# A change to a kernel

A Trainium2 kernel in raw Bass. Each change is traced through the code before it is run; then its result is given, and at the end why.

## The inputs

From the reference program:

~~~python
kernel_name = 'mk_sandwich_d2_jaxref_r8_92eb59'
~~~

The reference program's inputs, by name, type and shape:

~~~text
L0_attn_resid: float32 [4, 512, 128]
L0_attn_W_Q: float32 [32, 128, 32]
L0_attn_W_K: float32 [32, 128, 32]
L0_attn_W_V: float32 [256, 128, 1]
L0_attn_W_O: float32 [256, 1, 128]
L0_attn_b_Q: float32 [32, 32]
L0_attn_b_K: float32 [32, 32]
L0_attn_b_V: float32 [256, 1]
L0_attn_virtual_k: float32 [16, 32, 32]
L0_attn_virtual_v: float32 [16, 256, 1]
L0_ffn_wqkv: float32 [2, 128, 1536]
L0_ffn_q_scale: float32 [2, 64]
L0_ffn_k_scale: float32 [2, 64]
L0_ffn_wo: float32 [2, 512, 128]
L0_ffn_ln_g: float32 [2, 128]
L0_ffn_ln_b: float32 [2, 128]
L0_ffn_w1: float32 [2, 128, 682]
L0_ffn_b1: float32 [2, 682]
L0_ffn_w2: float32 [2, 341, 128]
L0_ffn_b2: float32 [2, 128]
L1_attn_gamma: float32 [128]
L1_attn_beta: float32 [128]
L1_attn_Wq: float32 [128, 128]
L1_attn_Wk: float32 [128, 128]
L1_attn_Wv: float32 [128, 128]
L1_attn_Wr: float32 [128, 128]
L1_attn_u_bias: float32 [16, 8]
L1_attn_v_bias: float32 [16, 8]
L1_attn_Wo: float32 [128, 128]
L1_attn_bo: float32 [128]
L1_attn_rel_pos_emb: float32 [1251, 128]
L1_ffn_w_gate: int32 [384, 128]
L1_ffn_w_up: int32 [384, 128]
L1_ffn_w_down: int32 [128, 384]
~~~

## The kernel

This version passes the check below. Parts that the changes do not touch are left out, as marked.

~~~python
from contextlib import ExitStack
import numpy as np
import concourse.bass as bass
from concourse import mybir
ALU = mybir.AluOpType
ACT = mybir.ActivationFunctionType
AX = mybir.AxisListType
F32 = mybir.dt.float32
F32R = mybir.dt.float32r
BF16 = mybir.dt.bfloat16
I32 = mybir.dt.int32
P = 128
B, N, D = 4, 512, 128
NT = N // P
TT = B * NT
EPS = 1e-5
BIG = -1e30
AH, AD, AR, AV = 32, 32, 8, 16
# ... lines 19 to 23 left out
class Chain:
    def __init__(self, eng, sem):
        self.eng, self.sem, self.n = eng, sem, 0
    def add(self, ins):
        self.n += 1
        ins.then_inc(self.sem, 1)
    def wait(self):
        self.eng.wait_ge(self.sem, self.n)
    def step(self, ins):
        self.add(ins)
        self.wait()
class Store:
    def __init__(self, nc, ctx, tag):
        self.nc, self.ctx, self.tag = nc, ctx, tag
    def sb(self, name, shape, dt=F32):
        return self.ctx.enter_context(self.nc.sbuf_tensor(f"{self.tag}_{name}", shape, dt))
    def sem(self, name):
        return self.ctx.enter_context(self.nc.semaphore(f"{self.tag}_{name}"))
    def sems(self, *names):
        return [self.sem(n) for n in names]
def clear(nc, sems):
    nums = sorted(s.num for s in sems)
    starts = [n for n in nums if n - 1 not in nums]
    ends = [n + 1 for n in nums if n + 1 not in nums]
    for first, end in zip(starts, ends):
        nc.all_engine_barrier(sems_to_clear=range(first, end))
def causal_attention(nc, X, zd, sd, ps, c, d):
    with ExitStack() as ctx:
# ... lines 52 to 57 left out
        bias = s.sb("bias", [P, 2, 4])
        vk = s.sb("vk", [P, 2, AV])
        mask = s.sb("mask", [P, N + AV])
        with ExitStack() as ctx0:
            s0 = Store(nc, ctx0, "a0")
# ... lines 63 to 66 left out
            st = s0.sb("st", [P, TT, 6])
            mv = s0.sb("mv", [P, TT, 2])
            rstd = s0.sb("rstd", [P, TT])
# ... lines 70 to 74 left out
                def _(sp):
                    sp.dma_start(X[:], d["x"].rearrange("b (t p) d -> p (b t) d", p=P)).then_inc(x_in, 16)
                    sp.dma_start(wv[:], d["a_wv"]).then_inc(w_in, 16)
                    sp.dma_start(bv[:], d["a_bv"]).then_inc(w_in, 16)
                    sp.dma_start(mask[:], d["a_mask"]).then_inc(m_in, 16)
                    sp.dma_start(own[:], d["a_own"]).then_inc(m_in, 16)
                    for b in range(B):
                        sp.dma_start(V[P - AV:P, b, NT - 1, :], d["a_vv"]).then_inc(vv_in, 16)
                    sp.wait_ge(m_in, 32)
                    sp.wait_ge(vv_in, 16 * B)
                @block.gpsimd
                def _(pool):
                    nc.gpsimd.memset(x0[:], 0.0).then_inc(zeroed, 1)
                    pool.wait_ge(stats_done, 1)
                    nc.gpsimd.tensor_tensor(rstd[:], mv[:, :, 1], c["mhalf"][:, 0:TT], ALU.pow).then_inc(pow_done, 1)
# ... lines 90 to 120 left out
                def _(pe):
                    for t in range(TT):
                        pe.wait_ge(xn_done, t + 1)
                        if t >= 4:
                            pe.wait_ge(xt_used, t - 3)
                        nc.tensor.transpose(ps[:, t % 4, 0:P], xn[:, t % 2, :], c["ident"][:]).then_inc(xt_done, 1)
                    pe.wait_ge(w_in, 32)
                    pe.wait_ge(xt_used, TT)
                    pe.wait_ge(x0_done, B)
                    for n in range(TT + B):
                        if n >= 2:
                            pe.wait_ge(v_done, n - 1 if n - 2 < TT else TT + GH * (n - 1 - TT))
                        if n < TT:
                            r = P - AV if n % NT == NT - 1 else P
                            nc.tensor.matmul(ps[0:r, 4 + n % 2, 0:AH * AR], xnT[:, P * n + AV:P * n + AV + r], wv[:],
                                             start=True, stop=True).then_inc(v_ready, 1)
                        else:
                            lhs = x0[:, n - TT].rearrange("p h k -> p (h k)")
                            nc.tensor.matmul(ps[:, 4 + n % 2, 0:AH * AR], lhs, wv[:],
                                             start=True, stop=True).then_inc(v_ready, 1)
                @block.scalar
                def _(act):
                    act.wait_ge(zeroed, 1)
                    for t in range(TT):
                        act.wait_ge(xt_done, t + 1)
                        if t % NT == 0:
                            first = ps[:, t % 4, 0:AV].rearrange("p (o k) -> p o k", o=1).to_broadcast([P, GH, AV])
                            nc.scalar.copy(x0[:, t // NT, :, 0:AV], first).then_inc(x0_done, 1)
                        nc.scalar.copy(xnT[:, P * t:P * t + P], ps[:, t % 4, 0:P]).then_inc(xt_used, 1)
            clear(nc, names)
        attention_groups(nc, s, zd, sd, ps, c, d, xnT, V, V0, own, W, bias, vk, mask)
def attention_groups(nc, s, zd, sd, ps, c, d, xnT, V, V0, own, W, bias, vk, mask):
# ... lines 153 to 157 left out
    SCALE = AD ** -0.5
# ... lines 159 to 172 left out
    tab = s.sb("tab", [P, 2, N])
# ... lines 174 to 178 left out
    w_in, z_out = (w0, w1), (z0, z1)
    bounce = [[nc.dram_tensor(f"bounce{k}{m}", (2, P, KN), F32, kind="Internal").ap() for m in range(4)] for k in range(2)]
    stk = [s.sems(f"stk{k}0", f"stk{k}1") for k in range(2)]
    STK = 16 * 2 * 4
    PJ, O, SA, SC, TB = 0, 1, 2, 4, 5
    S_of = {3: 0, 2: 528, 1: 1024, 0: 1296}
    S = ps[:, SA:SC + 1, :].rearrange("p a n -> p (a n)")
# ... lines 186 to 190 left out
    filled = lambda st: STK * (st // 2 + 1)
    loaded = lambda st: 48 * (st // 4 + 1)
    with nc.Block() as block:
        @block.sync
        def _(sp):
# ... lines 196 to 203 left out
            def stack(st, m):
                i, k = m // 2, 4 * st + m
                width_ = (N, KN)[m % 2]
                dst, halves = ((Qst, (qh, ql)), (Kst, (kh, kl)))[m % 2]
# ... lines 208 to 216 left out
            def store(bb):
                g, b = bb // B, bb % B
                sp.wait_ge(z_ev, bb + 1)
                for h in range(GH):
                    r = GH * AR * g + AR * h
                    sp.dma_start(zd[b, r:r + AR, :], zs[SW * h:SW * h + AR, bb % 2, :]).then_inc(z_out[bb % 2], 16)
# ... lines 223 to 225 left out
            sp.dma_start(tab[:], d["a_tab"]).then_inc(tab_in, 16)
# ... lines 227 to 242 left out
        def _(pool):
            def add_pair(st, m):
# ... lines 245 to 247 left out
                nc.gpsimd.tensor_tensor(half, half, rot[:, 2 * (m % 2) + 1, :], ALU.add).then_inc(added, 1)
# ... lines 249 to 280 left out
        def _(pe):
            def project(st, n):
# ... lines 283 to 286 left out
                if st % 2 == 0 and n == 0:
                    pe.wait_ge(w_in[buf(st)], loaded(st))
                nc.tensor.matmul(ps[:, PJ, :], W[:, buf(st), n % 4, :], xnT[:, b * N:(b + 1) * N], start=True, stop=True)\
                    .then_inc(pj_ready, 1)
            def scores(u, part):
# ... lines 292 to 294 left out
                if h == 0 and part == 0:
                    pe.wait_ge(stk[st % 2][i], filled(st))
# ... lines 297 to 363 left out
        def _(v):
            def rotate_half(st, n):
# ... lines 366 to 369 left out
                nc.vector.scalar_tensor_tensor(rot[:, n % 4, :], ps[:, PJ, :], bias[:, buf(st), n % 4:n % 4 + 1], tab[:, n % 2, :],
                                               ALU.add, ALU.mult).then_inc(stt_done, 1)
            def maxima(u, part):
# ... lines 373 to 376 left out
                for qt in PARTS[part][1]:
                    w = width(qt)
                    nc.vector.tensor_tensor_reduce(
                        out=Pm[:, u % 2, qt, 0:w], in0=S[:, S_of[qt]:S_of[qt] + w], in1=mask[:, N + AV - w:N + AV],
                        scale=-SCALE, scalar=-BIG, op0=ALU.add, op1=ALU.min, accum_out=nm[:, u % 2, qt:qt + 1]).then_inc(nm_ready, 1)
# ... lines 382 to 392 left out
            def group_values(bb):
# ... lines 394 to 396 left out
                nc.vector.tensor_copy(
                    Vm[:, bb % 2].rearrange("p t (h x) -> p t h x", h=GH)[:, :, :, 0:AR],
                    V[:, b, :, g * GH * AR:(g + 1) * GH * AR].rearrange("p t (h r) -> p t h r", h=GH)).then_inc(vm_done, 1)
                nc.vector.tensor_tensor(V0m[:, bb % 2, :].rearrange("p (h x) -> p h x", h=GH)[:, :, 0:AR],
                                        V0[:, b, g, :].rearrange("p (o r) -> p o r", o=1).to_broadcast([P, GH, AR]),
                                        own[:].rearrange("p (h o) -> p h o", o=1).to_broadcast([P, GH, AR]),
                                        ALU.mult).then_inc(vm_done, 1)
# ... lines 404 to 409 left out
            v.wait_ge(w_in[0], 48)
# ... lines 411 to 413 left out
            for k in range(2):
                nc.vector.memset(Vm[:, k].rearrange("p t (h x) -> p t h x", h=GH)[:, :, :, AR:AR + 1], 1.0).then_inc(ones_done, 1)
                nc.vector.tensor_copy(V0m[:, k].rearrange("p (h x) -> p h x", h=GH)[:, :, AR], own[:]).then_inc(ones_done, 1)
# ... lines 417 to 432 left out
        def _(act):
            def split_hi(st, m):
# ... lines 435 to 439 left out
                if m % 2:
                    if st % 2 == 0:
                        act.wait_ge(w_in[buf(st)], loaded(st))
                    nc.scalar.copy(kh[:, m // 2, N:KN], vk[:, buf(st), :])
                nc.scalar.copy(hi[:, m // 2, 0:N], rot[:, 2 * (m % 2), :]).then_inc(hi_done, 1)
            def exps(u):
                for part, tiles in PARTS:
                    act.wait_ge(nm_ready, 4 * u + 2 * part + 2)
                    for qt in tiles:
                        row = Pm[:, u % 2, qt, 0:width(qt)]
                        nc.scalar.activation(row, row, ACT.Exp, scale=-1.0, bias=nm[:, u % 2, qt:qt + 1]).then_inc(exp_done, 1)
# ... lines 451 to 458 left out
                split_hi(0, m)
            for k in range(UNITS + 1):
                if k < UNITS:
                    exps(k)
                if k >= 1:
                    evacuate(k - 1)
                if k % 2 == 1 and k < UNITS and k // U + 1 < STEPS:
                    split_hi(k // U + 1, k % U // 2)
    clear(nc, [*names, *stk[0], *stk[1]])
def rope_tables():
    freq = (np.float32(10000.0) ** (np.arange(AD // 2, dtype=np.float32) / np.float32(AD / 2))).astype(np.float32)
    freq = np.concatenate([freq, freq])
    ang = (np.arange(N, dtype=np.float32)[:, None] / freq[None, :]).astype(np.float32)
    sign = np.where(np.arange(AD) < AD // 2, -1.0, 1.0)
    cos, sin = np.cos(ang).T, np.sin(ang).T * sign[:, None]
    t = np.stack([cos, sin], axis=1)
    return np.tile(t, (GH, 1, 1)).astype(np.float32)
def by_group(w):
    w = w.reshape(AG, GH, w.shape[1], w.shape[2]).transpose(0, 2, 1, 3)
    return w.reshape(AG, w.shape[1], -1)
def swap(w):
    return np.roll(w, w.shape[-1] // 2, axis=-1)
def arrays_of(i):
    a = {"x": i["L0_attn_resid"]}
    wq, wk, bq, bk = i["L0_attn_W_Q"], i["L0_attn_W_K"], i["L0_attn_b_Q"], i["L0_attn_b_K"]
    a["a_w"] = np.stack([by_group(w) for w in (wq, swap(wq), wk, swap(wk))], axis=2)
    a["a_b"] = np.stack([by_group(b[:, None, :])[:, 0] for b in (bq, swap(bq), bk, swap(bk))], axis=2)
    a["a_vk"] = by_group(i["L0_attn_virtual_k"].transpose(1, 0, 2)).reshape(AG, AV, P).transpose(0, 2, 1)
    a["a_vv"] = i["L0_attn_virtual_v"].reshape(AV, AH * AR)
# ... lines 488 to 570 stand in the diff
        self.mv = s.sb(name + "_mv", [P, NT, 2])
        self.rstd = s.sb(name + "_rstd", [P, NT])
        self.out = s.sb(name + "_out", [P, NT, D])
    def variance(self, nc, link, x, eps):
        for t in range(NT):
            link.add(nc.vector.bn_stats(self.st[:, t, :], x[:, t, :]))
        link.wait()
        for t in range(NT):
            link.add(nc.vector.bn_aggr(self.mv[:, t, :], self.st[:, t, :]))
        link.wait()
        return nc.vector.tensor_scalar(self.mv[:, :, 1], self.mv[:, :, 1], eps, None, ALU.add)
    def power(self, nc, c):
        return nc.gpsimd.tensor_tensor(self.rstd[:], self.mv[:, :, 1], c["mhalf"][:, 0:NT], ALU.pow)
    def apply(self, nc, link, out, x):
        for t in range(NT):
            link.add(nc.vector.tensor_scalar(out[:, t, :], x[:, t, :], self.mv[:, t, 0:1], self.rstd[:, t:t + 1],
                                             ALU.subtract, ALU.mult))
        link.wait()
FL, FH, FD = 2, 8, 64
FI = FH * FD
FW = 64
HID = int(D * 4 * 2 / 3)
HP = FH // 2
HC = 3
# ... lines 595 to 601 stand in the diff
            "wqkv": s.sb("wqkv", [P, FL, 3 * FI]), "wo": s.sb("wo", [P, FL, 4, D]), "w1": s.sb("w1", [P, FL, 2, HW]),
            "w2": s.sb("w2", [P, FL, HC, D]), "b1": s.sb("b1", [P, FL, 2, HC]), "lgb": s.sb("lgb", [P, FL, 2]),
            "tab": s.sb("tab", [P, FL, 2, 2, NT, FD]), "band": s.sb("band", [P, 2, P]),
            "xb": s.sb("xb", [P, TT, D]), "hT": s.sb("hT", [P, B, N + 1]), "kT": s.sb("kT", [P, HP, B, FW + N]),
            "Vb": s.sb("Vb", [P, 4, FH, FE]), "Vs": s.sb("Vs", [P, 8, FH, FE]), "HT": s.sb("HT", [P, 2, HC, 2 * P]),
# ... lines 607 to 661 stand in the diff
        self.x = self.b * NT + self.t
        self.pair = n // 2
def local_items(nc, s, X, ps, c, tt):
    ITEMS = FL * TT
    PAIRS = ITEMS // 2
    SLOTS = ITEMS + 9
    wqkv, wo, w1, w2, b1, lgb, tab, band = (tt[k] for k in ("wqkv", "wo", "w1", "w2", "b1", "lgb", "tab", "band"))
    xb, hT, kT, Vb, Vs, HT, none = (tt[k] for k in ("xb", "hT", "kT", "Vb", "Vs", "HT", "none"))
    SQ = s.sb("SQ", [P, 2, 2 * FI])
    R1 = s.sb("R1", [P, 2, 2 * FI])
    R2 = s.sb("R2", [P, 2, 2 * FI])
    ss = s.sb("ss", [P, 2, 2 * FH])
    rr = s.sb("rr", [P, 4, 2 * FH])
    qT = s.sb("qT", [P, 2, HP, P])
    Sm = s.sb("Sm", [P, 2, FH, P])
    nb = s.sb("nb", [P, 2, FH])
    PT = s.sb("PT", [P, 2, FH, P])
    rs = s.sb("rs", [P, 2, 2, HP])
    on = s.sb("on", [P, 2, FI])
    oT = s.sb("oT", [P, 2, 4, P])
    hs = s.sb("hs", [P, 8, D])
    st = s.sb("st", [P, 4, 6])
    mv = s.sb("mv", [P, 4, 2])
    rstd = s.sb("rstd", [P, 4])
    hn = s.sb("hn", [P, 4, D])
    hT2 = s.sb("hT2", [P, 2, 2 * P])
    G = s.sb("G", [P, 2, 2 * P])
    fst = s.sb("fst", [P, 2, 6])
    fmv = s.sb("fmv", [P, 2, 2])
    frstd = s.sb("frstd", [P, 2])
    fo = s.sb("fo", [P, 2, D])
    names = (x_tr, hT_ev, qk_ready, v_ready, sq_done, v_ev, rope_done, add_done, sq_used, ss_done, rr_done, kmul_done,
             qkT_ready, qT_ev, kT_ev, s_ready, sm_done, exp_done, pt_ready, pt_ev, pv_done, on_done, oT_ready, oT_ev,
             y_ready, resid_done, var_done, pow_done, hn_done, hn_tr, hn_ev, up_ready, gelu_done, h_done, y2_ready, r2_done,
             fin_var, fin_pow, fin_done, link_) = s.sems(
# ... lines 697 to 700 left out
    vs_in = s.sems("vs0", "vs1", "vs2", "vs3")
    hs_in = s.sems("hs0", "hs1", "hs2", "hs3")
# ... lines 703 to 706 left out
    both = ps[:, Q:K + 1, :].rearrange("p a n -> p (a n)")
# ... lines 708 to 714 left out
    with nc.Block() as block:
        @block.sync
        def _(sp):
            def spread_values(i):
# ... lines 719 to 722 left out
                sp.dma_start(Vs[FW:P, n % 8], Vb[0:FW, n % 4]).then_inc(vs_in[n % 4], 16)
                if i.t < NT - 1:
                    sp.dma_start(Vs[0:FW, (n + 4) % 8], Vb[FW:P, n % 4]).then_inc(vs_in[n % 4], 16)
            def shift(i):
# ... lines 727 to 731 left out
                sp.dma_start(hs[1:P, n % 8, FW:D], xb[0:P - 1, i.x, FW:D]).then_inc(landed, 16)
                sp.dma_start(hs[:, n % 8, 0:FW], xb[:, i.x, 0:FW]).then_inc(landed, 16)
                if i.t == 0:
                    sp.dma_start(hs[0:1, n % 8, FW:D], none[:]).then_inc(landed, 16)
                if i.t < NT - 1:
                    sp.dma_start(hs[0:1, (n + 4) % 8, FW:D], xb[P - 1:P, i.x, FW:D]).then_inc(landed, 16)
# ... lines 738 to 743 left out
        def _(pe):
            def turn_x(i):
# ... lines 746 to 749 left out
                if ups_before(i.n):
                    pe.wait_ge(h_done, HC * ups_before(i.n))
                if i.l:
                    pe.wait_ge(r2_done, (i.n - TT) // 2 + 1)
                nc.tensor.transpose(ps[:, V, 0:P], xb[:, i.x, :], c["ident"][:]).then_inc(x_tr, 1)
# ... lines 755 to 796 left out
            def values(i, slot):
# ... lines 798 to 803 left out
                if ups_before(slot + 1):
                    pe.wait_ge(h_done, HC * ups_before(slot + 1))
# ... lines 806 to 820 left out
            def out_product(i):
                n = i.n
                pe.wait_ge(oT_ev, n + 1)
                for j in range(4):
                    ins = nc.tensor.matmul(ps[:, O0, 0:D], oT[:, n % 2, j, :], wo[:, i.l, j, :], start=(j == 0), stop=(j == 3))
                ins.then_inc(y_ready, 1)
# ... lines 827 to 832 left out
            def up(p, k, n):
                l = 2 * p // TT
                if k == 0:
# ... lines 836 to 838 left out
                    if p:
                        pe.wait_ge(h_done, HC * p)
# ... lines 841 to 843 left out
                else:
                    pe.wait_ge(h_done, HC * p + 1)
# ... lines 846 to 849 left out
            def down(p, n):
                l = 2 * p // TT
                pe.wait_ge(h_done, HC * (p + 1))
# ... lines 853 to 890 left out
        def _(act):
            def take_x(i):
                act.wait_ge(x_tr, i.n + 1)
                at = P * i.t
                nc.scalar.copy(hT[0:FW, i.b, at:at + P], ps[0:FW, V, 0:P]).then_inc(hT_ev, 1)
                nc.scalar.copy(hT[FW:D, i.b, at + 1:at + 1 + P], ps[FW:D, V, 0:P]).then_inc(hT_ev, 1)
# ... lines 897 to 902 left out
            def take_v(i):
# ... lines 904 to 908 left out
                nc.scalar.copy(Vb[:, n % 4, :, 0:FD], ps[:, V, :].rearrange("p (h e) -> p h e", e=FD)).then_inc(v_ev, 1)
            def take_h(p):
                l = 2 * p // TT
                act.wait_ge(hn_tr, p + 1)
                nc.scalar.activation(hT2[:, p % 2, :], ps[:, V, 0:2 * P], ACT.Identity, scale=lgb[:, l, 0:1],
                                     bias=lgb[:, l, 1:2]).then_inc(hn_ev, 1)
            def take_out(i):
                n = i.n
                act.wait_ge(oT_ready, n + 1)
                if n >= 2:
                    act.wait_ge(y_ready, n - 1)
                nc.scalar.copy(oT[:, n % 2].rearrange("p j n -> p (j n)"), ps[:, T, :]).then_inc(oT_ev, 1)
            def take_qk(i):
# ... lines 922 to 925 left out
                nc.scalar.copy(kT[:, :, i.b, at:at + P], ps[:, S1, :].rearrange("p (h n) -> p h n", n=P)).then_inc(kT_ev, 1)
# ... lines 927 to 933 left out
            def exps(i):
                n = i.n
                for h in range(FH):
                    act.wait_ge(sm_done, FH * n + h + 1)
                    row = Sm[:, n % 2, h, :]
# ... lines 939 to 971 left out
        def _(pool):
            def add(i):
                n = i.n
                pool.wait_ge(rope_done, 3 * n + 3)
                nc.gpsimd.tensor_tensor(R1[:, n % 2], R1[:, n % 2], R2[:, n % 2], ALU.add).then_inc(add_done, 1)
# ... lines 977 to 981 left out
                nc.gpsimd.tensor_tensor(rr[:, n % 4, :], ss[:, n % 2, :], c["mhalf"][:, 0:2 * FH], ALU.pow).then_inc(rr_done, 1)
# ... lines 983 to 987 left out
                nc.gpsimd.tensor_tensor(rstd[:, n % 4:n % 4 + 1], mv[:, n % 4, 1:2], c["mhalf"][:, 0:1], ALU.pow).then_inc(pow_done, 1)
            def last_deviation(p):
                pool.wait_ge(fin_var, p - PAIRS // 2 + 1)
                nc.gpsimd.tensor_tensor(frstd[:], fmv[:, :, 1], c["mhalf"][:, 0:2], ALU.pow).then_inc(fin_pow, 1)
# ... lines 992 to 1001 left out
        def _(v):
            link = Chain(v, link_)
# ... lines 1004 to 1033 left out
            def mask(i):
# ... lines 1035 to 1039 left out
                for h in range(FH):
                    hp, z = h // 2, h % 2
                    nc.vector.tensor_tensor_reduce(
                        out=Sm[:, n % 2, h, :], in0=ps[:, S0 + z, P * hp:P * hp + P], in1=band[:, min(i.t, 1), :],
                        scale=rr[:, n % 4, h:h + 1], scalar=-BIG, op0=ALU.add, op1=ALU.min,
# ... lines 1045 to 1054 left out
            def residual(i):
                v.wait_ge(y_ready, i.n + 1)
                nc.vector.tensor_tensor(xb[:, i.x, :], xb[:, i.x, :], ps[:, O0, 0:D], ALU.add).then_inc(resid_done, 1)
# ... lines 1058 to 1132 left out
def xpos_tables():
# ... lines 1134 to 1138 left out
    base = ((half + 0.4 * FD) / (1.4 * FD)).astype(np.float32)
    power = ((t - N // 2) / float(FW // 2)).astype(np.float32)
    scale = (base[None, :] ** power[:, None]).astype(np.float32)
    scale = np.concatenate([scale, scale], axis=-1)
# ... lines 1143 to 1151 left out
def rows(v):
# ... lines 1153 to 1157 left out
def arrays_of_layers(i):
    qs, ks = i["L0_ffn_q_scale"], i["L0_ffn_k_scale"]
    w2 = chunked(i["L0_ffn_w2"].transpose(0, 2, 1))
# ... lines 1161 to 1172 left out
RH, RD = 16, 8
# ... lines 1174 to 1177 left out
def relative_attention(nc, X, ps, c, d):
    with ExitStack() as ctx:
# ... lines 1180 to 1185 left out
        wo = s.sb("wo", [P, D])
        bo = s.sb("bo", [P, D])
        hm = s.sb("hm", [P, RG])
        sel = s.sb("sel", [RH, P])
# ... lines 1190 to 1192 left out
def make_rows(nc, s, X, ps, c, d, QU, QV, K, R, V, wo, bo, hm, sel):
# ... lines 1194 to 1202 left out
    with nc.Block() as block:
        @block.sync
        def _(sp):
            for dst, src in ((w, "r_w"), (gb, "r_gb"), (uv, "r_uv"), (emb, "r_emb"), (wo, "r_wo"), (bo, "r_bo"), (hm, "r_hm"),
                             (sel, "r_sel")):
                sp.dma_start(dst[:], d[src]).then_inc(w_in, 16)
            sp.wait_ge(w_in, 128)
        @block.gpsimd
        def _(pool):
            for k in range(2 * B):
                pool.wait_ge(var_, k + 1)
                (n1, n2)[k % 2].power(nc, c).then_inc(pow_, 1)
# ... lines 1215 to 1239 left out
        def _(act):
            act.wait_ge(r_ready, 1)
            nc.scalar.copy(R[:], ps[:, 6:8, :].rearrange("p a n -> p (a n)")).then_inc(r_ev, 1)
            for b in range(B):
                act.wait_ge(tr, b + 1)
                if b >= 2:
                    act.wait_ge(p_ready, 3 * (b - 1))
                nc.scalar.activation(xT[:, b % 2, :], ps[:, bank(b), :], ACT.Identity, scale=gb[:, 0:1], bias=gb[:, 1:2])\
                    .then_inc(xT_done, 1)
                act.wait_ge(p_ready, 3 * b + 3)
                nc.scalar.copy(V[:, b].rearrange("p t n -> p (t n)"), ps[:, bank(b) + 3, :]).then_inc(v_ev, 1)
        @block.vector
        def _(v):
            link = Chain(v, link_)
            def norms(b):
                xs = X[:, b * NT:b * NT + NT, :]
# ... lines 1256 to 1276 left out
def relative_heads(nc, s, X, ps, c, QU, QV, K, R, V, wo, bo, hm, sel):
# ... lines 1278 to 1282 left out
    BUFS, SCRATCH = 3, 6
# ... lines 1284 to 1293 left out
    sums = s.sb("sums", [P, 2, NT, RH])
# ... lines 1295 to 1298 left out
    nrm = Norm(s, "n")
# ... lines 1300 to 1307 left out
    SCALE = RD ** -0.5
    at = lambda n: (n // (QUAD * RG), n // QUAD % RG, n // RG % NT, n % RG)
# ... lines 1310 to 1312 left out
    with nc.Block() as block:
        @block.sync
        def _(sp):
            for k in range(PAIRS + 1):
                if k < PAIRS:
                    sp.wait_ge(bd_ev, 4 * (k + 1))
                    if k >= SCRATCH:
                        sp.wait_ge(rd[k % SCRATCH], 16 * (k // SCRATCH))
                    sp.dma_start(spill[k % SCRATCH].rearrange("t p n -> p t n"), BD[:, k % BUFS]).then_inc(wr[k % BUFS], 16)
                if k >= 1:
                    m = k - 1
                    sp.wait_ge(wr[m % BUFS], 16 * (m // BUFS + 1))
                    if m >= SCRATCH:
                        sp.wait_ge(t_ready, 2 * (m - SCRATCH + 1))
                    a = spill[m % SCRATCH]
                    skew = bass.AP(tensor=a.tensor, offset=P - 1, ap=[[BW - 1, P], [P * BW, 2], [1, N]])
                    sp.dma_start(Sx[:, m % SCRATCH], skew).then_inc(rd[m % SCRATCH], 16)
            for k in range(SCRATCH):
                sp.wait_ge(rd[k], 16 * len(range(k, PAIRS, SCRATCH)))
        @block.gpsimd
        def _(pool):
            nc.gpsimd.memset(Vm[:], 0.0).then_inc(zeroed, 1)
            for b in range(B):
                pool.wait_ge(var_, b + 1)
                nrm.power(nc, c).then_inc(pow_, 1)
        @block.tensor
        def _(pe):
            def relative(n, half, k):
# ... lines 1341 to 1345 left out
                rows = slice(32 * g, 32 * g + 32)
# ... lines 1347 to 1349 left out
            def content(n, half):
# ... lines 1351 to 1355 left out
                rows, cols = slice(32 * g, 32 * g + 32), slice(N // 2 * half, N // 2 * half + N // 2)
# ... lines 1357 to 1412 left out
        def _(act):
# ... lines 1414 to 1421 left out
            def exps(n):
                b, r, lt, g = at(n)
                act.wait_ge(sx_done, n + 1)
                row = Sx[:, n // 2 % SCRATCH, n % 2, :]
                h = RG * g + r
                nc.scalar.activation(row, row, ACT.Exp, scale=-1.0, bias=nb[:, n % 8:n % 8 + 1],
                                     accum_out=sums[:, b % 2, lt, h:h + 1]).then_inc(exp_done, 1)
# ... lines 1429 to 1450 left out
        def _(v):
            link = Chain(v, link_)
            def mask(dst, src, quad, done, free, per):
                if quad >= 2:
                    v.wait_ge(free, per * (quad - 1))
                nc.vector.tensor_scalar(dst[:, quad % 2, :], src[:, quad // RG, :], hm[:, quad % RG:quad % RG + 1], None,
                                        ALU.mult).then_inc(done, 1)
            def add(n):
                m = n // 2
                v.wait_ge(ac_ready, n + 1)
                v.wait_ge(rd[m % SCRATCH], 16 * (m // SCRATCH + 1))
                if n >= 8:
                    v.wait_ge(exp_done, n - 7)
                row = Sx[:, m % SCRATCH, n % 2, :]
                nc.vector.tensor_tensor_reduce(out=row, in0=ps[:, AC + n % 2, :], in1=row, scale=-SCALE, scalar=-BIG, op0=ALU.add,
                                               op1=ALU.min, accum_out=nb[:, n % 8:n % 8 + 1]).then_inc(sx_done, 1)
# ... lines 1467 to 1474 left out
            def finish(b, part):
                if part == 0:
# ... lines 1477 to 1479 left out
                    nc.vector.reciprocal(rs[:], sums[:, b % 2]).then_inc(rs_done, 1)
                elif part == 1:
                    v.wait_ge(rs_ready, b + 1)
                    nc.vector.tensor_tensor(oT[:], oT[:], ps[:, O, :], ALU.mult).then_inc(on_done, 1)
                elif part == 2:
                    v.wait_ge(y_ready, b + 1)
                    for t in range(NT):
                        nc.vector.tensor_tensor(yb[:, t, :], ps[:, O, P * t:P * t + P], bo[:], ALU.add).then_inc(y_done, 1)
                    v.wait_ge(y_done, NT * (b + 1))
                    nrm.variance(nc, link, yb, EPS).then_inc(var_, 1)
                else:
                    v.wait_ge(pow_, b + 1)
                    nrm.apply(nc, link, nrm.out, yb)
                    xs = X[:, b * NT:b * NT + NT, :]
                    nc.vector.tensor_tensor(xs, xs, nrm.out[:], ALU.add).then_inc(x_done, 1)
# ... lines 1495 to 1511 left out
            v.wait_ge(x_done, B)
    clear(nc, [*names, *wr, *rd])
GHID = 384
GC = GHID // P
QSCALE = 1.0 / 127.0
def gated_feed_forward(nc, X, ps, c, d):
    with ExitStack() as ctx:
# ... lines 1519 to 1521 left out
        with ExitStack() as ctx0:
            s0 = Store(nc, ctx0, "g0")
            gui = s0.sb("gui", [P, 2, GHID], I32)
            di = s0.sb("di", [P, GC, D], I32)
            names = w_in, done = s0.sems("w_in", "done")
            with nc.Block() as block:
                @block.sync
                def _(sp):
                    sp.dma_start(gui[:], d["g_wgu"]).then_inc(w_in, 16)
                    sp.dma_start(di[:], d["g_wd"]).then_inc(w_in, 16)
                @block.vector
                def _(v):
                    v.wait_ge(w_in, 32)
                    nc.vector.tensor_scalar(wgu[:], gui[:], QSCALE, None, ALU.mult).then_inc(done, 1)
                    nc.vector.tensor_scalar(wd[:], di[:], QSCALE, None, ALU.mult).then_inc(done, 1)
                    v.wait_ge(done, 2)
# ... lines 1538 to 1541 left out
        HT = s.sb("HT", [P, 2, GC, P])
        n_in, n_out = Norm(s, "ni"), Norm(s, "no")
        names = (norm_done, tr, xT_done, up_ready, g_done, h_done, hT_ready, hT_ev, y_ready, x_done, link_, var_, pow_) = s.sems(
            *"norm_done tr xT_done up_ready g_done h_done hT_ready hT_ev y_ready x_done link var pow".split())
        XT, UP, HTB, Y = 0, 1, 5, 6
# ... lines 1547 to 1553 left out
        with nc.Block() as block:
            @block.gpsimd
            def _(pool):
                for k, norm in enumerate(NORMS):
                    pool.wait_ge(var_, k + 1)
                    norm.power(nc, c).then_inc(pow_, 1)
            @block.tensor
            def _(pe):
# ... lines 1562 to 1583 left out
                def down(n):
                    b, t = n // NT, n % NT
                    pe.wait_ge(hT_ev, n + 1)
                    if t == 0 and b >= 2:
                        pe.wait_ge(x_done, b - 1)
# ... lines 1589 to 1591 left out
                    ins.then_inc(y_ready, 1)
# ... lines 1593 to 1603 left out
            def _(act):
                def take_x(b):
                    act.wait_ge(tr, b + 1)
                    nc.scalar.copy(xT[:, b % 2, :], ps[:, XT, :]).then_inc(xT_done, 1)
                take_x(0)
                for n in range(TT + 1):
                    if n < TT:
                        act.wait_ge(up_ready, n + 1)
                        if n >= 2:
                            act.wait_ge(h_done, n - 1)
                        nc.scalar.activation(G[:, n % 2, :], ps[:, UP + 2 * (n % 2), 0:GHID], ACT.Silu).then_inc(g_done, 1)
                    if n >= 1:
                        m = n - 1
                        act.wait_ge(hT_ready, m + 1)
                        if m >= 2:
                            act.wait_ge(y_ready, m - 1)
                        nc.scalar.copy(HT[:, m % 2].rearrange("p k n -> p (k n)"), ps[:, HTB, 0:GHID]).then_inc(hT_ev, 1)
                    if n % NT == NT - 1 and n // NT + 1 < B:
                        take_x(n // NT + 1)
            @block.vector
            def _(v):
                link = Chain(v, link_)
                norms = 0
                def enter(b):
                    nonlocal norms
                    norms += 1
                    xs = X[:, b * NT:b * NT + NT, :]
                    n_in.variance(nc, link, xs, EPS).then_inc(var_, 1)
                    v.wait_ge(pow_, norms)
                    if b >= 1:
                        v.wait_ge(tr, b)
                    for t in range(NT):
                        nc.vector.tensor_scalar(n_in.out[:, t, :], xs[:, t, :], n_in.mv[:, t, 0:1], n_in.rstd[:, t:t + 1],
                                                ALU.subtract, ALU.mult).then_inc(norm_done, 1)
                def leave(b):
                    nonlocal norms
                    norms += 1
                    xs = X[:, b * NT:b * NT + NT, :]
                    y = ps[:, Y + b % 2, :].rearrange("p (t n) -> p t n", n=D)
                    v.wait_ge(y_ready, NT * (b + 1))
                    n_out.variance(nc, link, y, EPS).then_inc(var_, 1)
                    v.wait_ge(pow_, norms)
                    n_out.apply(nc, link, n_out.out, y)
                    nc.vector.tensor_tensor(xs, xs, n_out.out[:], ALU.add).then_inc(x_done, 1)
                    v.wait_ge(x_done, b + 1)
                enter(0)
                for n in range(TT):
# ... lines 1651 to 1653 left out
                    nc.vector.tensor_tensor(H[:, n % 2, :], ps[:, UP + 1 + 2 * (n % 2), 0:GHID], G[:, n % 2, :],
                                            ALU.mult).then_inc(h_done, 1)
# ... lines 1656 to 1661 left out
def arrays_of_rest(i):
    emb = i["L1_attn_rel_pos_emb"][MAX_LEN - (N - 1):MAX_LEN - (N - 1) + RW]
    p = np.arange(P)
    return {
        "r_w": np.stack([i["L1_attn_Wq"], i["L1_attn_Wk"], i["L1_attn_Wv"], i["L1_attn_Wr"]], axis=1),
        "r_gb": np.stack([i["L1_attn_gamma"], i["L1_attn_beta"]], axis=1),
        "r_uv": np.stack([i["L1_attn_u_bias"].reshape(P), i["L1_attn_v_bias"].reshape(P)], axis=1),
        "r_emb": emb.T,
        "r_wo": i["L1_attn_Wo"],
        "r_bo": rows(i["L1_attn_bo"]),
        "r_sel": (np.arange(P)[None, :] // RD == np.arange(RH)[:, None]).astype(np.float32),
        "r_hm": ((p[:, None] % 32) // RD == np.arange(RG)[None, :]).astype(np.float32),
        "g_wgu": np.stack([i["L1_ffn_w_gate"].T, i["L1_ffn_w_up"].T], axis=1),
        "g_wd": i["L1_ffn_w_down"].T.reshape(GC, P, D).transpose(1, 0, 2),
    }
def program(nc, d, out):
    with ExitStack() as ctx:
        s = Store(nc, ctx, "m")
        X = s.sb("X", [P, TT, D])
        c = {"ident": s.sb("ident", [P, P]), "mhalf": s.sb("mhalf", [P, 16])}
        ps = ctx.enter_context(nc.psum_tensor("ps", [P, 8, 512], F32))
        names = c_in, c_done, done = s.sems("c_in", "c_done", "done")
        with nc.Block() as block:
            @block.sync
            def _(sp):
                sp.dma_start(c["ident"][:], d["ident"]).then_inc(c_in, 16)
                sp.wait_ge(c_in, 16)
            @block.vector
            def _(v):
                nc.vector.memset(c["mhalf"][:], -0.5).then_inc(c_done, 1)
                v.wait_ge(c_done, 1)
        clear(nc, names)
# ... lines 1694 to 1701 stand in the diff
            @block.sync
            def _(sp):
                sp.dma_start(out.rearrange("b (t p) d -> p (b t) d", p=P), X[:]).then_inc(done, 16)
                sp.wait_ge(done, 16)
def kernel(**inputs):
    import concourse.bacc as bacc
    from concourse.bass_utils import run_bass_kernel_spmd
    i = {k: np.asarray(v) for k, v in inputs.items()}
    arrays = {"in_" + k: np.ascontiguousarray(v) for k, v in (arrays_of(i) | arrays_of_layers(i) | arrays_of_rest(i)).items()}
    nc = bacc.Bacc("TRN2", target_bir_lowering=False, num_devices=1)
    d = {k[3:]: nc.dram_tensor(k, v.shape, mybir.dt.from_np(v.dtype), kind="ExternalInput").ap() for k, v in arrays.items()}
    out = nc.dram_tensor("out", (B, N, D), F32, kind="ExternalOutput").ap()
    program(nc, d, out)
    r = run_bass_kernel_spmd(nc, [arrays], core_ids=[0])
    return r.results[0]["out"]
~~~

## The check

Each version is built for the chip and then run in the instruction-level simulator with its race detector on. The run must end, and the outputs must be finite and agree with the reference within bounds. A version can fail by a data race, a semaphore race, a deadlock, NaN or inf, wrong values, a read of memory that it has not written, or a refusal by the build. The simulator fills memory that was never written with NaN and refuses most reads of bytes that still belong to an earlier tile.

## Change 1, to the kernel above

~~~diff
--- before.py
+++ after.py
@@ -488,83 +488,13 @@
     a["a_wv"] = i["L0_attn_W_V"].reshape(AH * AR, D).T
     a["a_bv"] = np.broadcast_to(i["L0_attn_b_V"].reshape(1, AH * AR), (P, AH * AR))
     a["a_wo"] = i["L0_attn_W_O"].reshape(2, P, D).transpose(1, 0, 2)
-    a["a_sel"] = np.repeat(np.eye(AH, dtype=np.float32), AR, axis=1).reshape(AH, 2, P)
+    a["a_sel"] = np.tile(np.repeat(np.eye(AH, dtype=np.float32), AR, axis=1).reshape(AH, 2, P), (B, 1, 1))
     a["a_tab"] = rope_tables()
     a["a_own"] = np.repeat(np.eye(GH, dtype=np.float32), AD, axis=0)
     a["ident"] = np.eye(P, dtype=np.float32)
     kk = np.arange(P)
     a["a_mask"] = np.concatenate([np.zeros((P, N + AV - P)), np.where(kk[None, :] > kk[:, None], BIG, 0.0)], axis=1).astype(np.float32)
     return a
-def output_and_residual(nc, X, zd, sd, ps, c, d):
-    with ExitStack() as ctx:
-        s = Store(nc, ctx, "o")
-        wo = s.sb("wo", [P, 2, D])
-        sel = s.sb("sel", [AH, 2, P])
-        z = s.sb("z", [P, B, 2, N])
-        sums = s.sb("sums", [AH, B, N])
-        nrm = Norm(s, "on")
-        names = w_in, z_in, s_in, r_done, r_ready, z_done, y_done, link_, pow_, var_ = s.sems(
-            *"w_in z_in s_in r_done r_ready z_done y_done link pow var".split())
-        with nc.Block() as block:
-            @block.sync
-            def _(sp):
-                sp.dma_start(sums[:], sd.rearrange("b h n -> h b n")).then_inc(s_in, 16)
-                sp.dma_start(sel[:], d["a_sel"]).then_inc(w_in, 16)
-                for b in range(B):
-                    sp.dma_start(z[:, b], zd[b].rearrange("(j p) n -> p j n", p=P)).then_inc(z_in, 16)
-                sp.dma_start(wo[:], d["a_wo"]).then_inc(w_in, 16)
-                sp.wait_ge(w_in, 32)
-            @block.tensor
-            def _(pe):
-                def spread(b):
-                    pe.wait_ge(r_done, b + 1)
-                    for j in range(2):
-                        if b >= 1:
-                            pe.wait_ge(z_done, 2 * b - 1 + j)
-                        nc.tensor.matmul(ps[:, 1 + j, :], sel[:, j, :], sums[:, b, :], start=True, stop=True)\
-                            .then_inc(r_ready, 1)
-                pe.wait_ge(w_in, 32)
-                spread(0)
-                for b in range(B):
-                    if b + 1 < B:
-                        spread(b + 1)
-                    pe.wait_ge(z_done, 2 * b + 2)
-                    if b >= 2:
-                        pe.wait_ge(var_, 2 * (b - 2) + 2)
-                    for t in range(NT):
-                        for j in range(2):
-                            ins = nc.tensor.matmul(ps[:, 3 + b % 2, P * t:P * t + P], z[:, b, j, P * t:P * t + P], wo[:, j, :],
-                                                   start=(j == 0), stop=(j == 1))
-                    ins.then_inc(y_done, 1)
-            @block.gpsimd
-            def _(pool):
-                for b in range(B):
-                    pool.wait_ge(var_, 2 * b + 1)
-                    nrm.power(nc, c).then_inc(pow_, 1)
-            @block.vector
-            def _(v):
-                link = Chain(v, link_)
-                v.wait_ge(s_in, 16)
-                for b in range(B):
-                    nc.vector.reciprocal(sums[:, b, :], sums[:, b, :]).then_inc(r_done, 1)
-                v.wait_ge(z_in, 16 * B)
-                def scale(b):
-                    for j in range(2):
-                        v.wait_ge(r_ready, 2 * b + j + 1)
-                        nc.vector.tensor_tensor(z[:, b, j, :], z[:, b, j, :], ps[:, 1 + j, :], ALU.mult).then_inc(z_done, 1)
-                scale(0)
-                for b in range(B):
-                    if b + 1 < B:
-                        scale(b + 1)
-                    v.wait_ge(y_done, b + 1)
-                    y = ps[:, 3 + b % 2, :].rearrange("p (t n) -> p t n", n=D)
-                    nrm.variance(nc, link, y, EPS).then_inc(var_, 1)
-                    v.wait_ge(pow_, b + 1)
-                    nrm.apply(nc, link, nrm.out, y)
-                    nc.vector.tensor_tensor(X[:, NT * b:NT * b + NT, :], X[:, NT * b:NT * b + NT, :], nrm.out[:],
-                                            ALU.add).then_inc(var_, 1)
-                    v.wait_ge(var_, 2 * b + 2)
-        clear(nc, names)
 class Norm:
     def __init__(self, s, name):
         self.st = s.sb(name + "_st", [P, NT, 6])
@@ -595,7 +525,7 @@
 HW = HC * P
 ONE = P - 32
 FE = FD + 1
-def local_layers(nc, X, ps, c, d):
+def local_layers(nc, X, zd, sd, ps, c, d):
     with ExitStack() as ctx:
         s = Store(nc, ctx, "f")
         t = {
@@ -607,55 +537,185 @@
             "none": s.sb("none", [1, FW]),
         }
         with ExitStack() as ctx0:
-            s0 = Store(nc, ctx0, "f0")
-            base = s0.sb("base", [P, 2, 2, NT, FD])
-            sc = s0.sb("sc", [P, FL, 2, 2, FD])
-            st = s0.sb("st", [P, TT, 6])
-            mv = s0.sb("mv", [P, TT, 2])
-            rstd = s0.sb("rstd", [P, TT])
-            names = w_in, sc_in, filled, tabbed, stats, var_, pow_, xb_done = s0.sems(
-                *"w_in sc_in filled tabbed stats var pow xb_done".split())
-            with nc.Block() as block:
-                @block.sync
-                def _(sp):
-                    for dst, src in ((base, "f_base"), (sc, "f_sc")):
-                        sp.dma_start(dst[:], d[src]).then_inc(sc_in, 16)
-                    for name in ("wqkv", "wo", "w1", "w2", "b1", "lgb", "band"):
-                        sp.dma_start(t[name][:], d["f_" + name]).then_inc(w_in, 16)
-                    sp.wait_ge(w_in, 7 * 16)
-                @block.gpsimd
-                def _(pool):
-                    for k, name in enumerate(("kT", "hT", "Vs", "none")):
-                        nc.gpsimd.memset(t[name][:], 0.0).then_inc(filled, 1)
-                    nc.gpsimd.memset(t["Vb"][:, :, :, FD:FE], 1.0).then_inc(filled, 1)
-                    pool.wait_ge(filled, 5)
-                    nc.gpsimd.memset(t["HT"][ONE:P, :, HC - 1, :], 1.0).then_inc(filled, 1)
-                    pool.wait_ge(filled, 6)
-                    pool.wait_ge(var_, 1)
-                    nc.gpsimd.tensor_tensor(rstd[:], mv[:, :, 1], c["mhalf"][:, 0:TT], ALU.pow).then_inc(pow_, 1)
-                @block.vector
-                def _(v):
-                    for n in range(TT):
-                        nc.vector.bn_stats(st[:, n, :], X[:, n, :]).then_inc(stats, 1)
-                    v.wait_ge(stats, TT)
-                    for n in range(TT):
-                        nc.vector.bn_aggr(mv[:, n, :], st[:, n, :]).then_inc(stats, 1)
-                    v.wait_ge(stats, 2 * TT)
-                    nc.vector.tensor_scalar(mv[:, :, 1], mv[:, :, 1], EPS, None, ALU.add).then_inc(var_, 1)
-                    v.wait_ge(sc_in, 32)
-                    for l in range(FL):
-                        for cs in range(2):
-                            for n in range(NT):
-                                nc.vector.tensor_tensor(t["tab"][:, l, cs, :, n, :], base[:, cs, :, n, :], sc[:, l, cs, :, :],
-                                                        ALU.mult).then_inc(tabbed, 1)
-                    v.wait_ge(pow_, 1)
-                    for n in range(TT):
-                        nc.vector.tensor_scalar(t["xb"][:, n, :], X[:, n, :], mv[:, n, 0:1], rstd[:, n:n + 1],
-                                                ALU.subtract, ALU.mult).then_inc(xb_done, 1)
-                    v.wait_ge(xb_done, TT)
-                    v.wait_ge(tabbed, FL * 2 * NT)
-            clear(nc, names)
+            outputs_and_inputs(nc, Store(nc, ctx0, "o"), X, zd, sd, ps, c, d, t)
         local_items(nc, s, X, ps, c, t)
+def outputs_and_inputs(nc, s, X, zd, sd, ps, c, d, t):
+    wo = s.sb("wo", [P, 2, D])
+    sel = s.sb("sel", [P, 2, P])
+    z = s.sb("z", [P, B, 2, N])
+    sums = s.sb("sums", [P, N])
+    base = s.sb("base", [P, 2, 2, NT, FD])
+    sc = s.sb("sc", [P, FL, 2, 2, FD])
+    yn = s.sb("yn", [P, 2, NT, D])
+    st = s.sb("st", [P, 2, B, NT, 6])
+    mv = s.sb("mv", [P, 2, B, NT, 2])
+    rstd = s.sb("rstd", [P, 2, B, NT])
+    shift = s.sb("shift", [P, 2, B, NT])
+    names = (s_in, w_in, sc_in, fw_in, filled, tabbed, r_done, r_ready, z_done, y_ready, y_var, y_pow, y_shift, yn_done, x_done,
+             f_var, f_pow, f_shift, xb_done, link_) = s.sems(
+        *("s_in w_in sc_in fw_in filled tabbed r_done r_ready z_done y_ready y_var y_pow y_shift yn_done x_done "
+          "f_var f_pow f_shift xb_done link").split())
+    z_in = s.sems(*(f"z_in{b}" for b in range(B)))
+    Y = 4
+    with nc.Block() as block:
+        @block.sync
+        def _(sp):
+            sp.dma_start(sums[:], sd.rearrange("b h n -> (b h) n")).then_inc(s_in, 16)
+            sp.dma_start(sel[:], d["a_sel"]).then_inc(w_in, 16)
+            sp.dma_start(z[:, 0], zd[0].rearrange("(j p) n -> p j n", p=P)).then_inc(z_in[0], 16)
+            sp.dma_start(wo[:], d["a_wo"]).then_inc(w_in, 16)
+            for b in range(1, B):
+                sp.dma_start(z[:, b], zd[b].rearrange("(j p) n -> p j n", p=P)).then_inc(z_in[b], 16)
+            for dst, src in ((base, "f_base"), (sc, "f_sc")):
+                sp.dma_start(dst[:], d[src]).then_inc(sc_in, 16)
+            for name in ("wqkv", "wo", "w1", "w2", "b1", "lgb", "band"):
+                sp.dma_start(t[name][:], d["f_" + name]).then_inc(fw_in, 16)
+            sp.wait_ge(fw_in, 7 * 16)
+        @block.tensor
+        def _(pe):
+            def spread(b):
+                rows = slice(AH * b, AH * b + AH)
+                for j in range(2):
+                    if b >= 2:
+                        pe.wait_ge(z_done, 2 * (b - 2) + j + 1)
+                    nc.tensor.matmul(ps[:, 2 * (b % 2) + j, :], sel[rows, j, :], sums[rows, :], start=True, stop=True)\
+                        .then_inc(r_ready, 1)
+            def out_product(b):
+                pe.wait_ge(z_done, 2 * b + 2)
+                if b >= 2:
+                    pe.wait_ge(yn_done, NT * (b - 1))
+                for n in range(NT):
+                    for j in range(2):
+                        ins = nc.tensor.matmul(ps[:, Y + b % 2, P * n:P * n + P], z[:, b, j, P * n:P * n + P], wo[:, j, :],
+                                               start=(j == 0), stop=(j == 1))
+                ins.then_inc(y_ready, 1)
+            pe.wait_ge(w_in, 32)
+            pe.wait_ge(r_done, 1)
+            spread(0)
+            spread(1)
+            for b in range(B):
+                out_product(b)
+                if b + 2 < B:
+                    spread(b + 2)
+        @block.gpsimd
+        def _(pool):
+            def power_y(b):
+                pool.wait_ge(y_var, b + 1)
+                nc.gpsimd.tensor_tensor(rstd[:, 0, b, :], mv[:, 0, b, :, 1], c["mhalf"][:, 0:NT], ALU.pow).then_inc(y_pow, 1)
+            def power_f(b):
+                pool.wait_ge(f_var, b + 1)
+                nc.gpsimd.tensor_tensor(rstd[:, 1, b, :], mv[:, 1, b, :, 1], c["mhalf"][:, 0:NT], ALU.pow).then_inc(f_pow, 1)
+            def table(l, cs):
+                pool.wait_ge(sc_in, 32)
+                for k in range(2):
+                    row = sc[:, l, cs, k, :].rearrange("p (o e) -> p o e", o=1).to_broadcast([P, NT, FD])
+                    nc.gpsimd.tensor_tensor(t["tab"][:, l, cs, k, :, :], base[:, cs, k, :, :], row, ALU.mult).then_inc(tabbed, 1)
+            nc.gpsimd.memset(t["kT"][:, :, :, 0:FW], 0.0).then_inc(filled, 1)
+            pool.wait_ge(filled, 1)
+            nc.gpsimd.memset(t["hT"][FW:D, :, 0:1], 0.0).then_inc(filled, 1)
+            pool.wait_ge(filled, 2)
+            nc.gpsimd.memset(t["Vs"][0:FW, 0:4], 0.0).then_inc(filled, 1)
+            pool.wait_ge(filled, 3)
+            nc.gpsimd.memset(t["none"][:], 0.0).then_inc(filled, 1)
+            pool.wait_ge(filled, 4)
+            nc.gpsimd.memset(t["Vb"][:, :, :, FD:FE], 1.0).then_inc(filled, 1)
+            pool.wait_ge(filled, 5)
+            nc.gpsimd.memset(t["HT"][ONE:P, :, HC - 1, :], 1.0).then_inc(filled, 1)
+            pool.wait_ge(filled, 6)
+            table(0, 0)
+            power_y(0)
+            table(0, 1)
+            power_y(1)
+            power_f(0)
+            table(1, 0)
+            power_y(2)
+            power_f(1)
+            table(1, 1)
+            power_y(3)
+            power_f(2)
+            power_f(3)
+            pool.wait_ge(tabbed, 8)
+        @block.scalar
+        def _(act):
+            def normalise_y(b):
+                act.wait_ge(y_shift, b + 1)
+                if b >= 2:
+                    act.wait_ge(x_done, b - 1)
+                for n in range(NT):
+                    nc.scalar.activation(yn[:, b % 2, n, :], ps[:, Y + b % 2, P * n:P * n + P], ACT.Identity,
+                                         scale=rstd[:, 0, b, n:n + 1], bias=shift[:, 0, b, n:n + 1]).then_inc(yn_done, 1)
+            def normalise_x(b):
+                act.wait_ge(f_shift, b + 1)
+                for n in range(NT):
+                    nc.scalar.activation(t["xb"][:, NT * b + n, :], X[:, NT * b + n, :], ACT.Identity,
+                                         scale=rstd[:, 1, b, n:n + 1], bias=shift[:, 1, b, n:n + 1]).then_inc(xb_done, 1)
+            normalise_y(0)
+            for b in range(1, B):
+                normalise_y(b)
+                normalise_x(b - 1)
+            normalise_x(B - 1)
+            act.wait_ge(xb_done, TT)
+        @block.vector
+        def _(v):
+            link = Chain(v, link_)
+            def scale(b):
+                v.wait_ge(z_in[b], 16)
+                for j in range(2):
+                    v.wait_ge(r_ready, 2 * b + j + 1)
+                    nc.vector.tensor_tensor(z[:, b, j, :], z[:, b, j, :], ps[:, 2 * (b % 2) + j, :], ALU.mult).then_inc(z_done, 1)
+            def moments(k, b, x):
+                for n in range(NT):
+                    link.add(nc.vector.bn_stats(st[:, k, b, n, :], x[:, n, :]))
+                link.wait()
+                for n in range(NT):
+                    link.add(nc.vector.bn_aggr(mv[:, k, b, n, :], st[:, k, b, n, :]))
+                link.wait()
+                return nc.vector.tensor_scalar(mv[:, k, b, :, 1], mv[:, k, b, :, 1], EPS, None, ALU.add)
+            def moments_y(b):
+                v.wait_ge(y_ready, b + 1)
+                moments(0, b, ps[:, Y + b % 2, :].rearrange("p (t n) -> p t n", n=D)).then_inc(y_var, 1)
+            def moments_x(b):
+                v.wait_ge(x_done, b + 1)
+                moments(1, b, X[:, NT * b:NT * b + NT, :]).then_inc(f_var, 1)
+            def shift_y(b):
+                v.wait_ge(y_pow, b + 1)
+                nc.vector.scalar_tensor_tensor(shift[:, 0, b, :], mv[:, 0, b, :, 0], -1.0, rstd[:, 0, b, :],
+                                               ALU.mult, ALU.mult).then_inc(y_shift, 1)
+            def shift_x(b):
+                v.wait_ge(f_pow, b + 1)
+                nc.vector.scalar_tensor_tensor(shift[:, 1, b, :], mv[:, 1, b, :, 0], -1.0, rstd[:, 1, b, :],
+                                               ALU.mult, ALU.mult).then_inc(f_shift, 1)
+            def residual(b):
+                v.wait_ge(yn_done, NT * (b + 1))
+                xs = X[:, NT * b:NT * b + NT, :]
+                nc.vector.tensor_tensor(xs, xs, yn[:, b % 2], ALU.add).then_inc(x_done, 1)
+            v.wait_ge(s_in, 16)
+            nc.vector.reciprocal(sums[:], sums[:]).then_inc(r_done, 1)
+            scale(0)
+            scale(1)
+            moments_y(0)
+            scale(2)
+            shift_y(0)
+            moments_y(1)
+            residual(0)
+            moments_x(0)
+            shift_y(1)
+            scale(3)
+            shift_x(0)
+            moments_y(2)
+            residual(1)
+            moments_x(1)
+            shift_y(2)
+            shift_x(1)
+            moments_y(3)
+            residual(2)
+            moments_x(2)
+            shift_y(3)
+            shift_x(2)
+            residual(3)
+            moments_x(3)
+            shift_x(3)
+    clear(nc, [*names, *z_in])
 class Item:
     def __init__(self, n):
         self.n, self.l, self.t, self.b = n, n // TT, n % TT // B, n % B
@@ -1694,8 +1754,7 @@
         zd = nc.dram_tensor("zd", (B, AH * AR, N), F32, kind="Internal").ap()
         sd = nc.dram_tensor("sd", (B, AH, N), F32, kind="Internal").ap()
         causal_attention(nc, X, zd, sd, ps, c, d)
-        output_and_residual(nc, X, zd, sd, ps, c, d)
-        local_layers(nc, X, ps, c, d)
+        local_layers(nc, X, zd, sd, ps, c, d)
         relative_attention(nc, X, ps, c, d)
         gated_feed_forward(nc, X, ps, c, d)
         with nc.Block() as block:
~~~

### Trace

1. Hunks in order.
   - `a_sel` becomes (128, 2, 128) by `np.tile`.
   - `output_and_residual` is removed, with its block, its clear and its use of banks 1 to 4.
   - `local_layers` takes `zd, sd`. Its preparation block goes, and `outputs_and_inputs` merges both stages: PSUM banks 0 to 5, 24 semaphores, new `sums` [128, 512], `yn`, `shift`, and narrower memsets of `kT`, `hT`, `Vs`.
   - `program` calls the merged stage.

2. Shapes. The (32, 2, 128) array tiled by (4, 1, 1) gives (128, 2, 128), matching `sel`. `"b h n -> (b h) n"` gives 4*32 = 128 rows, so batch b sits on partitions 32b to 32b+31, and `slice(AH * b, AH * b + AH)` selects the same rows of `sel`. Stationary is [32, 128], moving is [32, 512], output is [128, 512], one bank. Starts are 0, 32, 64, 96, which the Trainium skill lists as legal row tiles.

3. Names and space. The unpacking has 20 names and the string has 20 words in the same order. Tag "o" keeps `o_wo` apart from `f_wo`. Scratch per partition is about 32,000 bytes (z 16,384; base and yn 4,096 each; sums and sc 2,048 each). The `t` tensors are 119,504 and `X`, `ident`, `mhalf` 8,768. The total is near 160,000, far below 208 KiB.

4. Do different row tiles meet in one bank? `2 * (b % 2) + j`: spread(0) uses banks 0 and 1, spread(1) banks 2 and 3, and out_product uses 4 and 5. Spread(2) returns to bank 0 after `pe.wait_ge(z_done, 1)` and bank 1 after 2, both after the scale reads. Spread(3) waits 3 and 4. The earlier matmul was complete before its reader started, so no two row tiles overlap in a bank.

5. Inputs of the matmuls. `sums` is loaded (s_in 16), inverted in place, and PE waits `r_done` 1. `sel` and `wo` are covered by `w_in` 32, the full count of two DMAs. Each `z[:, b]` has its own semaphore, awaited at 16 in scale. Out_product(b) waits z_done 2b+2, so both scaled halves are written. In bank 4 each column group runs start then stop before the next start, so clearing the bits does no harm.

6. Banks 4 and 5 on reuse. Out_product(2) writes bank 4 after `yn_done` 4, which is all of normalise_y(0). Normalise_y(0) itself follows y_shift 1, after the Vector reads of that bank completed through `link.wait()`. Out_product(3) waits 8. While ACT reads bank 4, moments_y(1) reads bank 5. No two engines share a bank.

7. Deadlock, by running the queues.
   - Vector: scale 0 and 1 (r_ready 4), moments_y(0) (y_ready 1, from z_done 2), scale(2) (r_ready 6; spread(2) follows out_product(0)), shift_y(0), moments_y(1), residual(0) (yn_done 4; ACT needs only y_shift 1), moments_x(0), shift_y(1), scale(3) (r_ready 8; spread(3) needs z_done 4).
   - Middle: moments_y(2) needs out_product(2), with z_done 6 and yn_done 4, both met. Residual(1) needs yn_done 8, from y_shift 2.
   - Residual(2) needs yn_done 12. ACT runs y0, y1, x0, y2; x0 needs f_shift 1, issued earlier, and y2 needs y_shift 3 and x_done 1.
   - Residual(3) needs 16: ACT passes x1 (f_shift 2) and y3 (y_shift 4, x_done 2).
   - Pool's order is y0, y1, f0, y2, f1, y3, f2, f3; the Vector variance order is the same. Tables between them wait only on `sc_in` 32. No cycle.

8. Do the statistics order correctly across engines? In moments, bn_stats, wait, bn_aggr, wait, then the EPS add increments `y_var` or `f_var`. Pool waits it, writes `rstd`, and Vector waits `y_pow` or `f_pow` before `shift`. ACT waits the shift semaphore, which implies the power and the bank. Each (k, b) has its own slot of `st`, `mv`, `rstd`, `shift`, so nothing is overwritten. The result y*rstd - mean*rstd equals the old subtract and multiply.

9. `yn` and `X`. `yn` slot b % 2 is rewritten at b = 2 after `x_done` 1, the residual that read it; at b = 3 after 2. Residual(b) waits NT*(b+1). Moments_x waits x_done b+1, and normalise_x(b) comes after f_shift b+1. It writes `t["xb"][:, NT * b + n, :]`, matching `self.x = self.b * NT + self.t`.

10. Operands. GpSimd touches only SBUF: `row` is a step-0 broadcast [128, 4, 64] against `base[:, cs, k]`, with four calls of two increments, and `tabbed` reaches the awaited 8. ACTIVATE takes per-partition scale and bias in SBUF with PSUM or SBUF input. Vector's multiply has one PSUM input. All legal.

11. Narrowed memsets. Who writes what was once zeroed?
   - `hT`: take_x writes rows 0:64 at columns 0 to 511 and rows 64:128 at 1 to 512; the memset covers column 0 of the upper rows. Lower rows' column 512 has no printed writer. The value-matmul lines are left out; output tiles of 128 from column P*t end at 511.
   - `Vs`: items 0 to 3 use slots 0 to 3, lower half zeroed and upper half by the first DMA. Slots 4 to 7's lower halves come from `Vs[0:FW, (n + 4) % 8]` of items 0 to 3. Item 16 reuses slot 0 with finite data from the t = 1 items; the old one-time memset left the same contents there.
   - `kT`: the 64 look-back columns are zeroed and copies of width 128 fill the rest. The definition of `at` in take_qk is left out; four tiles of 128 fill exactly the 512 remaining columns of FW + N.
   - `none`, the ones column of `Vb`, and the `HT` row are set as before.

12. Block end and the clear. Final values are awaited: ACT on f_shift 4 and xb_done 16; Vector on f_pow 4, x_done 4, yn_done 16, r_ready 8, y_ready 4; PE on z_done 8; Pool on f_var 4, tabbed 8, filled 6; SP on fw_in 112. `z_in` is in the cleared list. The removed waits on `tabbed` and `xb_done` moved to Pool and ACT. No increment remains pending at the clear.

13. Weighing. No fault was found. The riskiest new access is the narrowed `hT`, `Vs` and `kT` initialisation, closed for printed readers by `Vs[0:FW, (n + 4) % 8]` and the take_x copies. Among orderings, the reuse of bank 4 is closed by `pe.wait_ge(yn_done, NT * (b - 1))`. The remaining doubt is the left-out readers. The forecast is a pass.

Verdict before the run: it passes the check (chance of passing: 88 in 100).

### Result

The version passed the check. It also gave the right result on a Trainium2 chip.

## Why change 1 passed

A near version failed with a data race:

~~~text
RaceCondition: Serialization hazard (Pool instruction with Q7 core 4 writing SBUF partitions 64-79 then Pool instruction with Q7 core 0 writing SBUF partitions 64-79): the earlier instruction is Pool instruction #299 and engine Pool is only synchronized with Pool instructions through #298 when the current instruction issues; two Q7 cores both reading, or both writing, the same 16 SBUF partitions at the same time can corrupt data and hang the Pool engine (seen on trn2 hardware). Make the Pool engine wait for the earlier instruction's completion before it issues the current one.
Earlier instruction:
[cut]
~~~

From that version to this one:

~~~diff
--- before.py
+++ after.py
@@ -612,9 +612,15 @@
                     nc.gpsimd.tensor_tensor(t["tab"][:, l, cs, k, :, :], base[:, cs, k, :, :], row, ALU.mult).then_inc(tabbed, 1)
             nc.gpsimd.memset(t["kT"][:, :, :, 0:FW], 0.0).then_inc(filled, 1)
+            pool.wait_ge(filled, 1)
             nc.gpsimd.memset(t["hT"][FW:D, :, 0:1], 0.0).then_inc(filled, 1)
+            pool.wait_ge(filled, 2)
             nc.gpsimd.memset(t["Vs"][0:FW, 0:4], 0.0).then_inc(filled, 1)
+            pool.wait_ge(filled, 3)
             nc.gpsimd.memset(t["none"][:], 0.0).then_inc(filled, 1)
+            pool.wait_ge(filled, 4)
             nc.gpsimd.memset(t["Vb"][:, :, :, FD:FE], 1.0).then_inc(filled, 1)
+            pool.wait_ge(filled, 5)
             nc.gpsimd.memset(t["HT"][ONE:P, :, HC - 1, :], 1.0).then_inc(filled, 1)
+            pool.wait_ge(filled, 6)
             table(0, 0)
             power_y(0)
@@ -629,5 +635,4 @@
             power_f(2)
             power_f(3)
-            pool.wait_ge(filled, 6)
             pool.wait_ge(tabbed, 8)
         @block.scalar
~~~

The easiest place to break is the Pool memset list. In a Pool compute instruction the Q7 cores are counted from the operand's start partition. `kT`'s memset starts at 0, so core 4 writes partitions 64-79. `t["hT"][FW:D, :, 0:1]` starts at 64, so core 0 writes those same partitions. `pool.wait_ge(filled, 1)` makes Pool wait for the first memset.

The near version lacked that line. Its message names core 4, then core 0, both writing 64-79, with Pool synchronized only through #298 while #299 is the earlier instruction. The pair is likely the `kT` and `hT` memsets.

The other waits cover more pairs. `filled, 2` orders `hT` before the later `Vb` memset, whose core 4 again writes 64-79. `filled, 5` and `filled, 6` stand around `t["HT"][ONE:P, ...]`, which starts at 96 and puts core 0 on 96-111, where core 6 works in `Vb` and `table(0, 0)`. The powers and tables all start at 0, so each core keeps its own partitions.

The rule comes from the message. The Trainium skill's GPSIMD page agrees that consecutive Pool instructions are no barrier between Q7 cores. In the old kernel the four whole-tile memsets started at 0, and waits on 5 and 6 already stood around `HT`. Narrowing `hT` to `[FW:D]` created the new need.

The trace in hindsight. The forecast rests on steps 4 to 9, whose bank, semaphore and queue counts recount correctly, but the trace never examined the hazard the near version hit. Step 10 checked the Pool operands for legality, step 11 asked only which bytes the narrowed memsets leave unwritten, and step 12 cited `filled` 6 as a final value. None looked at start partitions 64 and 96, or at the five waits between the memsets and the sixth before `table(0, 0)`. Step 11's doubt about column 512 of the lower `hT` rows, and about the `at` of `take_qk`, rested on left-out lines; the passing run settles that no unwritten read occurred in that run.

To carry over. When a Pool memset is narrowed to start at a partition other than 0, check which Q7 core now owns each group of 16 partitions, and that, between it and any other Pool instruction in which a different core also writes the same group, Pool waits for the completion of the earlier one.
